# A change to a kernel

A Trainium2 kernel in raw Bass. Each change is traced through the code before it is run; then its result is given, and at the end why.

## The inputs

From the reference program:

~~~python
kernel_name = 'mk_xattn_seq_d2_seqx_r4_ddf4c1'
~~~

The reference program's inputs, by name, type and shape:

~~~text
x: float32 [4, 512, 256]
ctx_768: float32 [4, 1601, 192]
L0_xattn_Wq1: float32 [256, 1024]
L0_xattn_Wk1: float32 [256, 1024]
L0_xattn_Wv1: float32 [256, 1024]
L0_xattn_Wo1: float32 [1024, 256]
L0_xattn_bo1: float32 [256]
L0_xattn_Wq2: float32 [256, 1024]
L0_xattn_Wk2: float32 [192, 1024]
L0_xattn_Wv2: float32 [192, 1024]
L0_xattn_Wo2: float32 [1024, 256]
L0_xattn_bo2: float32 [256]
L0_xattn_Wp: float32 [256, 2048]
L0_xattn_bp: float32 [2048]
L0_xattn_Wf: float32 [1024, 256]
L0_xattn_bf: float32 [256]
L0_xattn_g1: float32 [256]
L0_xattn_b1: float32 [256]
L0_xattn_g2: float32 [256]
L0_xattn_b2: float32 [256]
L0_xattn_g3: float32 [256]
L0_xattn_b3: float32 [256]
L1_xattn_sq_w: float32 [256, 256]
L1_xattn_sk_w: float32 [256, 256]
L1_xattn_sv_w: float32 [256, 256]
L1_xattn_so_w: float32 [256, 256]
L1_xattn_so_b: float32 [256]
L1_xattn_cq_w: float32 [256, 256]
L1_xattn_ck_w: float32 [192, 256]
L1_xattn_cv_w: float32 [192, 256]
L1_xattn_co_w: float32 [256, 256]
L1_xattn_co_b: float32 [256]
L1_xattn_n1_g: float32 [256]
L1_xattn_n1_b: float32 [256]
L1_xattn_n2_g: float32 [256]
L1_xattn_n2_b: float32 [256]
L1_xattn_n3_g: float32 [256]
L1_xattn_n3_b: float32 [256]
L1_xattn_n4_g: float32 [256]
L1_xattn_n4_b: float32 [256]
L1_xattn_f1_w1: float32 [256, 1024]
L1_xattn_f1_b1: float32 [1024]
L1_xattn_f1_w2: float32 [1024, 256]
L1_xattn_f1_b2: float32 [256]
L1_xattn_f2_w1: float32 [256, 1024]
L1_xattn_f2_b1: float32 [1024]
L1_xattn_f2_w2: float32 [1024, 256]
L1_xattn_f2_b2: float32 [256]
~~~

## The kernel

This version passes the check below. Parts that the changes do not touch are left out, as marked.

~~~python
import math
from contextlib import ExitStack, suppress
from typing import Callable, NamedTuple
import concourse.bass as bass
from concourse import mybir
F32 = mybir.dt.float32
F32R = mybir.dt.float32r
ALU = mybir.AluOpType
ACT = mybir.ActivationFunctionType
AX = mybir.AxisListType
P = 128
B = 4
NQ = 512
DIM = 256
KT = DIM // P
CTX = 192
CROWS = 2 * P
CREST = CTX - P
SC = 1601
SCP = SC + 1
# ... lines 21 to 29 left out
        self.name, self.layer, self.keys, self.cross = name, layer, keys, cross
# ... lines 31 to 33 left out
        self.inner = HEADS * self.dh
        self.groups_b = HEADS // self.G
        self.NG = B * self.groups_b
        self.kp = keys + keys % 2
        self.NC = -(-keys // P)
# ... lines 39 to 74 left out
def words(ap):
    return ap.bitcast(F32) if ap.dtype == F32R else ap
class Program:
    def __init__(self, nc, ins, out, keep):
        self.nc, self.ins, self.out, self.keep = nc, ins, out, keep
        self.phase_sems, self.old_sems, self.handles, self.old_handles = ExitStack(), ExitStack(), [], []
        self.done_sems, self.done_handles = ExitStack(), []
        def dram(name, shape, dt):
            return nc.dram_tensor(name, shape, dt, kind="Internal").ap()
        self.x = dram("x_scratch", [B, P, KT, NQ], F32)
        self.q, self.k, self.v, self.o = {}, {}, {}, {}
        for a in (SELF0, CROSS0, SELF1, CROSS1):
            self.q[a.name] = [dram(f"q_{p}_{a.name}", [a.NG, a.rows, NQ], F32) for p in ("hi", "lo")]
            self.k[a.name] = [dram(f"k_{p}_{a.name}", [a.NG, a.rows, a.kp], F32) for p in ("hi", "lo")]
            self.v[a.name] = dram(f"v_{a.name}", [B, P, a.NC, a.groups_b * P], F32)
            self.o[a.name] = [dram(f"o_{p}_{a.name}", [a.NG, P, NQ], F32) for p in ("hi", "lo")]
        self.maxima = [dram(f"maxima{n}", [32, P], F32) for n in range(2)]
        self.inverse = [dram(f"inverse{n}", [32, P], F32) for n in range(2)]
        self.fill = dram("fill", [32, 2, CROSS1.kp], F32)
        self.vec = self.sbuf("vectors", [P, NVEC], F32)
        self.ones = self.sbuf("ones", [P, P], F32)
# ... lines 96 to 101 stand in the diff
        handle = self.phase_sems.enter_context(self.nc.semaphore(name))
        self.handles.append(handle)
        return handle
    def start_phase(self):
# ... lines 106 to 108 left out
        self.phase_sems, self.handles = ExitStack(), []
# ... lines 110 to 127 left out
def setup_phase(pr):
# ... lines 129 to 131 left out
    with ExitStack() as st:
        block = st.enter_context(nc.Block())
        @block.sync
        def _(sp):
            sp.dma_start(pr.vec[:], pr.ins["vec"]).then_inc(vec_loaded, 16)
            sp.wait_ge(vec_loaded, 16)
        @block.gpsimd
        def _(pool):
            nc.gpsimd.memset(pr.ones[:], 1.0)
            nc.gpsimd.memset(pr.mean_ones[:], 1.0 / DIM)
            nc.gpsimd.memset(pr.ident[:], 0.0).then_inc(const_step, 1)
            nc.gpsimd.memset(pr.den_pick[:], 0.0).then_inc(const_step, 1)
            pool.wait_ge(const_step, 2)
            nc.gpsimd.affine_select(out=pr.ident[:], in_=pr.ident[:], compare_op=ALU.not_equal, fill=1.0,
                                    base=0, pattern=[[-1, P]], channel_multiplier=1).then_inc(const_step, 1)
# ... lines 147 to 152 stand in the diff
    a = attn[0]
    cross = a.cross
    ko = after[0].groups_b if after else 0
    qt = a.inner // P
    kcols = [(0, NQ)] if not cross else [(0, 402), (402, 400), (802, 400), (1202, 400)]
    VH = 2
    vw = a.inner // VH
    LAST = B - 1
    NX = 1 if after else 2
    NZ = 1 if after else 2
    ND, NA = 4, 4
    SPL, VPL = 6, 4
    OP = 2
    qs = [("q", m) for m in range(qt)]
    ks = [("k", m) for m in range(qt * len(kcols))]
    vs = [("v", m) for m in range(a.NC * VH)]
    kvs = sorted(ks + vs, key=lambda step: (step[1] + 0.5) / len(ks if step[0] == "k" else vs))
# ... lines 170 to 172 left out
    def of(b, steps):
        return [(kind, m, b) for kind, m in steps] if 0 <= b < B else []
    front = [("after", 0), ("after", 1), ("residual", 0)]
    mean, var_, scale, shift = ([(kind, 0)] for kind in ("mean", "var", "scale", "shift"))
# ... lines 177 to 188 stand in the diff
    rooted, scaled = sem("rooted"), sem("scaled")
    z_hi_done, z_done, hi_done = sem("z_hi_done"), sem("z_done"), sem("hi_done")
    split_stored = [sem(f"split_stored{s}") for s in range(SPL)]
    v_stored = [sem(f"v_stored{s}") for s in range(VPL)]
    fill_step, fill_stored = sem("fill_step"), sem("fill_stored")
    with ExitStack() as st:
        def sb(what, shape, dt=F32):
            return st.enter_context(nc.sbuf_tensor(f"{name}_{what}", shape, dt))
        weights = []
        def weight(which, p, t, n):
# ... lines 199 to 218 stand in the diff
        v_sb = sb("v_sb", [P, VPL, a.inner])
# ... lines 220 to 228 stand in the diff
                 attn[5]: [qv_raw[:, t] for t in range(2 * NZ - 2, 2 * NZ)]}
        if after:
            rooms[after[1]] = [t[:].rearrange("p k n -> p (k n)") for t in (xc, sq)]
        pieces, split_by = [], {}
        for which, hi, lo, p, t, n in weights:
            src = pr.ins[which].rearrange("(t p) n -> p t n", p=p)
            step = 1024 // n
            for room, t0 in zip(rooms[which], range(0, t, step)):
                stacked = cross and which in attn[4:6] and t0 == 1
                raw = room[0:p, 0:step * n].rearrange("p (t n) -> p t n", t=step)
                pieces.append((src[:, t0:t0 + step], hi[:, t0:t0 + step], lo[:, t0:t0 + step], raw, stacked))
# ... lines 240 to 242 left out
        if after:
            parts = [[("load_o", n)] for n in range(ko // OP)]
# ... lines 245 to 255 left out
            steps += of(LAST, qs)
# ... lines 257 to 266 left out
        split_no = {step: n for n, step in enumerate(s for s in steps if s[0] in "qk")}
        def last_d(kinds, b):
            return max(d_no[s] for s in steps if s[0] in kinds and s[2] == b) + 1
        def last_a(b):
            return max(a_no[s] for s in steps if s[0] == "v" and s[2] == b) + 1
# ... lines 272 to 286 left out
        def product5(out, x_, xsl, y, ysl):
# ... lines 288 to 291 left out
            for n, (p_, r_) in enumerate(pairs):
# ... lines 293 to 295 left out
        def _(sp):
            def load_x(b):
                dst = x_from if after else x[b % NX]
                sp.dma_start(dst[:], x_in[b]).then_inc(x_loaded[b % NX], 16)
            def load_o(b):
                for h in range(2):
                    sp.dma_start(words(o[h][:]), pr.o[after[0].name][h][b * ko:(b + 1) * ko]
                                 .rearrange("g p n -> p g n")).then_inc(o_loaded, 16)
            def load_context(b):
                sp.dma_start(ctx_raw[:], pr.ins["ctx"][b]).then_inc(ctx_loaded, 16)
            def load_pieces(first, last):
                for _, i, _ in split(first, last):
                    sp.dma_start(pieces[i][3], pieces[i][0]).then_inc(w_raw[i], 16)
            def store_split(step, scr, m, c0, w):
                n, b = split_no[step], step[2]
                sp.wait_ge(d_read, d_no[step] + 1)
                for part, src in zip(scr, (sp_hi, sp_lo)):
# ... lines 313 to 321 stand in the diff
            else:
                load_x(0)
                load_pieces(None, attn[5])
                load_x(1)
            for step in steps:
                kind, m, b = step
                if kind == "load_o":
                    part = slice(m * OP, (m + 1) * OP)
                    for h in range(2):
                        sp.dma_start(words(o[h][:, part]), pr.o[after[0].name][h][part].rearrange("g p n -> p g n"))\
                            .then_inc(o_first[m], 16)
                    if m == len(o_first) - 1:
                        sp.wait_ge(w_split, split_by[attn[5]])
                        load_pieces(after[1], attn[3])
                elif kind == "after" and m == 1 and b < LAST:
                    sp.wait_ge(d_tile, d_no[step] + 1)
                    load_o(b + 1)
                elif kind == "residual":
                    sp.wait_ge(x_summed[0], KT * (b + 1))
                    sp.dma_start(x_out[b], x[0][:]).then_inc(x_stored[0], 16)
                    if b < LAST:
                        load_x(b + 1)
                elif kind == "context" and m == 1 and b < LAST:
                    sp.wait_ge(ctx_split, KT * (b + 1))
                    load_context(b + 1)
                elif kind == "mean" and not after and b + NX < B:
                    sp.wait_ge(centred, 2 * (b + 1))
# ... lines 349 to 354 stand in the diff
                    sp.wait_ge(a_read, a_no[step] + 1)
                    r = a.chunk_rows(m // VH)
                    sp.dma_start(pr.v[a.name][b, 0:r, m // VH, :], v_sb[0:r, v_slot(m, b), :])\
                        .then_inc(v_stored[v_slot(m, b)], 16)
# ... lines 359 to 364 left out
            for s in range(SPL):
                sp.wait_ge(split_stored[s], 32 * len(range(s, len(split_no), SPL)))
# ... lines 367 to 369 left out
        def _(pool):
            pr.clear_old(pool)
            if fill:
                pool.wait_ge(z_done, 2)
                nc.gpsimd.memset(fill_rows[:], 0.0).then_inc(fill_step, 1)
                for n, row in enumerate((15, 31)):
                    pool.wait_ge(fill_step, n + 1)
                    nc.gpsimd.affine_select(out=fill_rows[:], in_=fill_rows[:], compare_op=ALU.not_equal, fill=-1.0,
                                            base=-row, pattern=[[0, 2], [0, CROSS1.kp]],
                                            channel_multiplier=1).then_inc(fill_step, 1)
        @block.tensor
        def _(pe):
            def free_d(step):
                if d_no[step] >= ND:
                    pe.wait_ge(d_read, d_no[step] - ND + 1)
                return d_bank(step)
            def statistic(out, src):
                for kt in range(KT):
                    last = nc.tensor.matmul(out, pr.mean_ones[:], src[:, kt, :], start=(kt == 0), stop=(kt == KT - 1))
                last.then_inc(d_tile, 1)
            for step in steps:
# ... lines 391 to 405 left out
                elif kind == "after":
                    if m == 0:
                        pe.wait_ge(o_loaded, 32 * b)
                    product3(free_d(step), wo, (slice(m * P, (m + 1) * P),), o, (slice(None),), ko).then_inc(d_tile, 1)
                elif kind == "mean":
                    if after:
                        pe.wait_ge(x_summed[0], KT * (b + 1))
                    else:
                        pe.wait_ge(x_loaded[b % NX], 16 * (b // NX + 1))
# ... lines 415 to 418 left out
                elif kind in ("q", "k", "v"):
                    pe.wait_ge(w_split, split_by[attn["qkv".index(kind) + 3]])
                    if kind == "q" or not cross:
                        pe.wait_ge(z_done, b + 1)
                    else:
                        pe.wait_ge(ctx_split, KT * (b + 1))
# ... lines 425 to 435 left out
                    else:
                        if a_no[step] >= NA:
                            pe.wait_ge(a_read, a_no[step] - NA + 1)
# ... lines 439 to 447 left out
        def _(act):
            for step in steps:
                kind, m, b = step
                if kind == "piece":
                    act.wait_ge(w_raw[m], 16)
                    nc.scalar.copy(pieces[m][1], pieces[m][3]).then_inc(w_hi, 1)
                elif kind == "mean":
                    for n, half in enumerate(HALVES):
                        act.wait_ge(centred, 2 * b + n + 1)
                        nc.scalar.activation(sq[:, :, half], xc[:, :, half], ACT.Square).then_inc(squared, 1)
                elif kind == "scale":
                    for n, half in enumerate(HALVES):
                        act.wait_ge(inverted, 2 * b + n + 1)
                        nc.scalar.activation(var[:, half], var[:, half], ACT.Sqrt).then_inc(rooted, 1)
                elif kind == "shift":
                    if b < NZ:
                        act.wait_ge(w_split, len(pieces))
                    if b >= NZ:
                        act.wait_ge(d_tile, last_d("q" if cross else "qk", b - NZ))
                        if not cross:
                            act.wait_ge(a_tile, last_a(b - NZ))
# ... lines 469 to 474 left out
                elif kind == "context":
                    if m == 0:
                        act.wait_ge(ctx_loaded, 16 * (b + 1))
                        if b:
                            act.wait_ge(d_tile, last_d("k", b - 1))
                            act.wait_ge(a_tile, last_a(b - 1))
                    nc.scalar.copy(c[0][:, m], ctx_raw[:, m]).then_inc(ctx_hi_done, 1)
                elif kind in ("q", "k"):
# ... lines 483 to 486 left out
                    if n >= SPL:
                        act.wait_ge(split_stored[n % SPL], 32 * (n // SPL))
                    nc.scalar.copy(sp_hi[:, n % SPL, 0:w], d_bank(step)[:, 0:w]).then_inc(hi_done, 1)
                elif kind == "v":
# ... lines 491 to 495 left out
                    nc.scalar.copy(v_sb[0:r, n % VPL, hf * vw:(hf + 1) * vw], a_bank(step)[0:r]).then_inc(a_read, 1)
        @block.vector
        def _(dve):
            for step in steps:
# ... lines 500 to 503 left out
                if kind == "piece":
                    dve.wait_ge(w_hi, m + 1)
                    hi, lo, raw, stacked = pieces[m][1:]
# ... lines 507 to 509 left out
                    else:
                        nc.vector.tensor_tensor(lo, raw, hi.bitcast(F32), ALU.subtract).then_inc(w_split, 1)
                elif kind == "residual":
# ... lines 513 to 516 left out
                        dve.wait_ge(d_tile, d_no["after", t, b] + 1)
                        nc.vector.scalar_tensor_tensor(out=xb[:, t, :], in0=d_bank(("after", t, b)),
                                                       scalar=pr.vcol(after[2], t), in1=x_from[:, t, :],
                                                       op0=ALU.add, op1=ALU.add).then_inc(x_summed[0], 1)
                    dve.wait_ge(x_summed[0], KT * (b + 1))
                    dve.sem_inc(d_read, KT)
                elif kind == "mean":
# ... lines 524 to 532 left out
                    dve.sem_inc(d_read, 1)
                elif kind == "var":
                    nc.vector.tensor_scalar(var[:], d_bank(step), EPS, None, ALU.add).then_inc(d_read, 1)
                    dve.wait_ge(d_read, d_no[step] + 1)
                    for half in HALVES:
                        nc.vector.reciprocal(var[:, half], var[:, half]).then_inc(inverted, 1)
# ... lines 539 to 554 left out
                elif kind == "context":
                    dve.wait_ge(ctx_hi_done, KT * b + m + 1)
                    nc.vector.tensor_tensor(c[1][:, m], ctx_raw[:, m], c[0][:, m].bitcast(F32), ALU.subtract)\
                        .then_inc(ctx_split, 1)
                elif kind in ("q", "k"):
                    n, w = split_no[step], NQ if kind == "q" else k_place(m)[2]
                    dve.wait_ge(hi_done, n + 1)
                    nc.vector.tensor_tensor(sp_lo[:, n % SPL, 0:w], d_bank(step)[:, 0:w],
                                            sp_hi[:, n % SPL, 0:w].bitcast(F32), ALU.subtract).then_inc(d_read, 1)
# ... lines 564 to 580 left out
def narrow_slots(a):
    slots = 3 if a.cross else 4
    shapes = {"k_stack": [P, 2, a.kp], "q_stack": [P, 2, NQ], "v": [P, a.NC, P]}
    return [n % slots for n in range(a.NG - slots, a.NG)], shapes
def narrow_regions(a):
    order, shapes = narrow_slots(a)
# ... lines 587 to 593 left out
def feed_phase(pr, name, after, ff, attn=None, x_in=None, x_out=None, before=None):
# ... lines 595 to 598 left out
    cross = a is not None and a.cross
    ko = after[0].groups_b
    qt = a.inner // P if attn else 0
# ... lines 602 to 604 left out
    LAST = B - 1
# ... lines 606 to 644 left out
        return kind in ("after", "mean", "var", "q", "k", "out") or (kind == "gate" and geglu)
    def takes_a(kind):
        return kind in ("gate", "v")
    ND, NA = 4, 4
    GR = 2 if geglu else 3
    SPL = 4 if cross else 3
    VPL = 8 if cross else 4
    NR = 16 if before else 8
    NO = 2 if before and not cross else 1
    EARLY = 0
    OP = 2
# ... lines 656 to 661 left out
    def sem(what):
        return pr.sem(f"{name}_{what}")
# ... lines 664 to 666 left out
    o_first = [sem(f"o_first{n}") for n in range(ko // OP)]
    w_raw = [sem(f"w_raw{s}") for s in range(8 if not before else 11 if geglu else 10 if cross else 5)]
    ctx_loaded, ctx_hi_done, ctx_split = sem("ctx_loaded"), sem("ctx_hi_done"), sem("ctx_split")
    d_tile, d_read, a_tile, a_read = sem("d_tile"), sem("d_read"), sem("a_tile"), sem("a_read")
# ... lines 671 to 675 left out
    split_stored = [sem(f"split_stored{s}") for s in range(SPL)]
    v_stored = [sem(f"v_stored{s}") for s in range(VPL)]
    pad_done = sem("pad_done")
    with ExitStack() as st:
        room_at, room_ends = narrow_regions(before) if before and not geglu else ({}, {})
        region_of = {what: region for region, tiles in FEED_PLACES.get(name, {}).items() for what in tiles}
        def put(what, shape, dt, at):
            with ExitStack() as below:
                if at:
                    below.enter_context(nc.sbuf_tensor(f"{name}_below_{what}", [P, at // 4], F32))
                return below.enter_context(nc.sbuf_tensor(f"{name}_{what}", shape, dt))
        def sb(what, shape, dt=F32):
            if not before:
                return st.enter_context(nc.sbuf_tensor(f"{name}_{what}", shape, dt))
            if geglu:
                starts[what] = 1024 * WP_AT[what]
                return put(what, shape, dt, starts[what])
            region = region_of.get(what, "top")
            at = room_at[region]
            room_at[region] += tile_bytes(shape)
            assert room_at[region] <= room_ends[region], (name, what, region)
            starts[what] = at
            return put(what, shape, dt, at)
        starts = {}
        weights = []
        def weight(which, p, t, n):
            pair = [sb(f"{which}_{h}", [p, t, n], F32R) for h in ("hi", "lo")]
            weights.append((which, pair[0], pair[1], p, t, n))
            return pair
        wo = weight(after[1], P, ko, DIM)
        if cross:
            wk = weight(attn[4], P, KT, a.inner)
            wv = weight(attn[5], P, KT, a.inner)
        w1 = weight(ff[3], P, KT, FF * (1 + geglu))
        w2 = weight(ff[5], P, FT, DIM)
        if attn:
            wq = weight(attn[3], P, KT, a.inner)
            if not cross:
                wk = weight(attn[4], P, KT, a.inner)
                wv = weight(attn[5], P, KT, a.inner)
        o = [[sb(f"o{n}_{h}", [P, ko, NQ], F32R) for h in ("hi", "lo")] for n in range(1 if geglu else NO)]
        x = [sb(f"x{n}", [P, KT, NQ]) for n in range(2)]
        x_from = sb("x_from", [P, KT, NQ])
        xc, sq = sb("xc", [P, KT, NQ]), sb("sq", [P, KT, NQ])
        ud = sq
        var = sb("var", [P, NQ])
        z = [[sb(f"z{ln}_{h}", [P, KT, NQ], F32R) for h in ("hi", "lo")] for ln in range(1 + bool(attn))]
        ln_vectors = [x_[1:3] for x_ in (ff, attn) if x_]
        if not before:
            with nc.sbuf_tensor(f"{name}_w_raw", [P, NR, 1024], F32) as raw_rooms:
                pass
        u = [sb(f"u_{h}", [P, FT, NQ], F32R) for h in ("hi", "lo")]
# ... lines 728 to 734 left out
        if attn:
            sp_hi, sp_lo = sb("split_hi", [P, SPL, NQ], F32R), sb("split_lo", [P, SPL, NQ], F32R)
            v_sb = sb("v_sb", [P, VPL, a.groups_b * P])
            if cross:
                if not before:
                    with nc.sbuf_tensor(f"{name}_ctx_raw", [P, 2, SCP], F32) as ctx_raw:
                        pass
                c = [sb(f"c_{h}", [P, 2, SCP], F32R) for h in ("lo", "hi")][::-1]
                if before:
                    ctx_raw = put("ctx_raw", [P, 2, SCP], F32, starts["c_lo"])
# ... lines 745 to 754 left out
        for which, hi, lo, p, t, n in weights:
            src = pr.ins[which].rearrange("(t p) n -> p t n", p=p)
# ... lines 757 to 765 left out
        if before and geglu:
            EARLY = split_by[after[1]]
# ... lines 768 to 770 left out
        elif before:
            EARLY = split_by[attn[5]] if cross else len(pieces) - 1
# ... lines 773 to 816 left out
        split_no = {step: n for n, step in enumerate(s for s in steps if s[0] in "qk")}
# ... lines 818 to 848 left out
        def load_second(sp):
            load_o(sp, 1)
# ... lines 851 to 857 left out
        def rest_of_piece(dve, m):
            dve.wait_ge(w_hi, m + 1)
            hi, lo, stacked = pieces[m][1], pieces[m][2], pieces[m][6]
# ... lines 861 to 878 left out
        if before:
            n_early = split_by[ff[3]] if geglu else EARLY
            early, late = range(n_early), range(n_early, EARLY)
# ... lines 882 to 903 left out
        def _(sp):
            def load_x(b):
                sp.dma_start(x_from[:], x_in[b]).then_inc(x_loaded, 16)
            def load_context(b):
                sp.dma_start(ctx_raw[:], pr.ins["ctx"][b]).then_inc(ctx_loaded, 16)
# ... lines 909 to 915 left out
            def load_pieces(first, last):
                for _, i, _ in split(first, last):
                    if i >= NR:
                        sp.wait_ge(w_split, i - NR + 1)
                    sp.dma_start(raw_piece(i), pieces[i][0]).then_inc(w_raw[i % NR], 16)
# ... lines 921 to 1017 left out
                                last = nc.tensor.matmul(d_bank(("after", t, b)), wo[wi][:, kt, t * P:(t + 1) * P],
                                                        o[0][yi][:, kt], start=(kt + wi + yi == 0),
                                                        stop=(kt == ko - 1 and wi == 1))
# ... lines 1021 to 1082 left out
        def _(act):
# ... lines 1084 to 1091 left out
            for step in steps:
# ... lines 1093 to 1145 left out
                elif kind == "v":
# ... lines 1147 to 1151 left out
                    dst = v_sb[0:r, n % VPL, :].rearrange("p (h m) -> p h m", m=32)[:, :, 0:16]
                    src = a_bank(step)[0:r, 0:vw].rearrange("p (h m) -> p h m", m=16)
                    nc.scalar.copy(dst, src).then_inc(a_read, 1)
        @block.vector
        def _(dve):
# ... lines 1157 to 1160 left out
            for step in steps:
# ... lines 1162 to 1176 left out
                        dve.wait_ge(d_tile, d_no["after", t, b] + 1)
                        nc.vector.scalar_tensor_tensor(out=xb[:, t, :], in0=d_bank(("after", t, b)),
                                                       scalar=pr.vcol(after[2], t), in1=x_from[:, t, :],
                                                       op0=ALU.add, op1=ALU.add).then_inc(x_summed, 1)
# ... lines 1181 to 1231 left out
                elif kind in ("q", "k"):
                    n, w = split_no[step], NQ if kind == "q" else k_place(m)[2]
                    dve.wait_ge(hi_done, n + 1)
                    nc.vector.tensor_tensor(sp_lo[:, n % SPL, 0:w], d_bank(step)[:, 0:w],
                                            sp_hi[:, n % SPL, 0:w].bitcast(F32), ALU.subtract).then_inc(d_read, 1)
def attend_narrow(pr, name, a, block, ahead):
    nc = pr.nc
    pr.join_phase()
    NC, KP, S, NB, NG = a.NC, a.kp, a.keys, a.NB, a.NG
    SLOTS = 3 if a.cross else 4
# ... lines 1242 to 1250 left out
    LAST = a.chunk_rows(NC - 1)
# ... lines 1252 to 1271 left out
    def sem(what):
        return pr.sem(f"{name}_{what}")
    loaded = [sem(f"loaded{s}") for s in range(SLOTS)]
# ... lines 1275 to 1278 left out
    max_stored, row_loaded = ([sem(f"{what}{n}") for n in range(2)] for what in ("max_stored", "row_loaded"))
    st_done, exp_done, pv_done, pv_copied = sem("st_done"), sem("exp_done"), sem("pv_done"), sem("pv_copied")
    den_loaded, inv_loaded = ([sem(f"{what}{s}") for s in range(OS)] for what in ("den_loaded", "inv_loaded"))
# ... lines 1282 to 1288 left out
    with ExitStack() as st:
        def sb(what, shape, dt=F32):
            return st.enter_context(nc.sbuf_tensor(f"{name}_{what}", shape, dt))
        kst, qst, v = {}, {}, {}
        slot_order, shapes = narrow_slots(a)
        for s in slot_order:
            kst[s] = sb(f"k_stack{s}", shapes["k_stack"], F32R)
            qst[s] = sb(f"q_stack{s}", shapes["q_stack"], F32R)
# ... lines 1297 to 1313 left out
        def _(sp):
            def load_kq(n):
                s = n % SLOTS
                if n >= SLOTS:
                    sp.wait_ge(st_done, (n - SLOTS + 1) * E)
                k_hi, k_lo = (t[n].rearrange("(j x) s -> x j s", j=2) for t in pr.k[a.name])
                q_hi, q_lo = (t[n].rearrange("(j x) s -> x j s", j=2) for t in pr.q[a.name])
                for part, (k_, q_) in enumerate(((k_hi, q_hi), (k_lo, q_hi), (k_hi, q_lo))):
                    sp.dma_start(words(kst[s][part:P:4]), k_).then_inc(loaded[s], 16)
                    sp.dma_start(words(qst[s][part:P:4]), q_).then_inc(loaded[s], 16)
# ... lines 1324 to 1326 left out
            def load_v(n):
# ... lines 1328 to 1331 left out
                if full < NC:
                    sp.dma_start(v[s][0:LAST, full:NC, :], vs[0:LAST, full:NC, :]).then_inc(v_loaded[s], 16)
# ... lines 1334 to 1366 left out
            def store(n):
# ... lines 1368 to 1371 left out
                for dst, src in zip(pr.o[a.name], (o_hi, o_lo)):
                    sp.dma_start(dst[n], words(src[:, n % OS, :])).then_inc(o_stored[n % OS], 16)
# ... lines 1374 to 1385 left out
            def groups_done(n):
                sp.wait_ge(st_done, n * E)
                sp.wait_ge(pv_done, 2 * n * NC)
            for i in range(NG + 3):
                if not a.cross and i == NG - 1:
                    groups_done(NG - 2)
                    for stored in stored_by(a.groups_b):
                        sp.wait_ge(*stored)
                    ahead.load_first(sp)
                if a.cross:
# ... lines 1396 to 1400 left out
                    if i == NG - 1:
                        groups_done(NG - 1)
                        for stored in stored_by(2 * a.groups_b):
                            sp.wait_ge(*stored)
# ... lines 1405 to 1434 left out
        def _(pe):
# ... lines 1436 to 1439 left out
            def maxima(p0, p1):
                for g in range(2 * p0, 2 * p1):
                    i, j, t, nb, r = item_of(g)
                    if g % NI == 0:
                        pe.wait_ge(loaded[i % SLOTS], 16 * 6 * (i // SLOTS + 1))
# ... lines 1445 to 1452 left out
            def scores(i, ch, j):
# ... lines 1454 to 1456 left out
                for r in range(2):
# ... lines 1458 to 1461 left out
                    nc.tensor.matmul(ring[0:keys, n % BANKS, :], kst[i % SLOTS][rows, j, ch * P:ch * P + keys],
                                     qst[i % SLOTS][rows, j, :], start=True, stop=True).then_inc(st_done, 1)
# ... lines 1464 to 1497 left out
        def _(act):
            def fill_rows():
                for s in range(SLOTS):
                    act.dma_start(words(kst[s][3:P:4]), pr.fill[:, :, 0:KP]).then_inc(filled[s], 16)
                    act.dma_start(words(qst[s][3:P:4]), pr.fill[:, :, 0:NQ]).then_inc(filled[s], 16)
# ... lines 1503 to 1537 left out
        def _(dve):
# ... lines 1539 to 1564 left out
            def blocks(g0, g1):
                for g in range(g0, g1):
                    i, j, t, nb, r = item_of(g)
                    c = 8 * r + 4 * j + t
                    dst = blk_max[:, i % 2, c, nb:nb + 1] if NB > 1 else row_max[:, i % 2, c:c + 1]
                    dve.wait_ge(item_done, g + 1)
                    nc.vector.reduce_max(dst, ring[:, item_place(g) % BANKS, 0:a.blk], AX.X).then_inc(item_read, 1)
# ... lines 1572 to 1599 left out
def attend_then_feed(pr, attend, names, a, **feed):
    stage = feed_phase(pr, names[1], before=a, **feed)
    block, ahead = next(stage)
# ... lines 1603 to 1605 left out
def attend_wide(pr, name, a, block=None, ahead=None):
# ... lines 1607 to 1611 left out
    NC, NCP, KP, S, NB, NG = a.NC, a.NCP, a.kp, a.keys, a.NB, a.NG
    SLOTS = 3 if a.cross else 5
# ... lines 1614 to 1621 left out
    LAST = a.chunk_rows(NC - 1)
    NV = 1 + (LAST < P)
# ... lines 1624 to 1643 left out
    place = {block: n for n, block in enumerate(users)}
    def score_bank(e):
        return place[False, e] % BANKS
    def max_bank(g):
# ... lines 1648 to 1655 stand in the diff
    max_stored, row_loaded = ([sem(f"{what}{n}") for n in range(2)] for what in ("max_stored", "row_loaded"))
    st_done, exp_done, pv_done, pv_copied = sem("st_done"), sem("exp_done"), sem("pv_done"), sem("pv_copied")
    pool_sum, dve_sum, merged, den_done = sem("pool_sum"), sem("dve_sum"), sem("merged"), sem("den_done")
    sums_turned, inverted, inv_turned = sem("sums_turned"), sem("inverted"), sem("inv_turned")
    divided, o_hi_done, o_lo_done = sem("divided"), sem("o_hi_done"), sem("o_lo_done")
    o_stored = [sem(f"o_stored{s}") for s in range(OS)]
    def stored_by(groups):
        return [(o_stored[s], 32 * len(range(s, groups, OS))) for s in range(OS)]
    with ExitStack() as st:
# ... lines 1665 to 1674 stand in the diff
        chunk_sum = sb("chunk_sum", [P, CS, 2, NQ])
        blk_max = sb("blk_max", [P, 2, 8, NB]) if NB > 1 else None
        row_max, row_turned = sb("row_max", [P, 2, 32]), sb("row_turned", [P, 2, 32])
        den, inv_cols = sb("den", [P, NQ]), sb("inv_cols", [P, 16])
        o_raw = sb("o_raw", [P, 2, NQ])
        o_hi, o_lo = sb("o_hi", [P, OS, NQ], F32R), sb("o_lo", [P, OS, NQ], F32R)
        ring = st.enter_context(nc.psum_tensor(f"{name}_ring", [P, BANKS, BANK], F32))
        sums = st.enter_context(nc.psum_tensor(f"{name}_sums", [P, BANK], F32))
        pv = st.enter_context(nc.psum_tensor(f"{name}_pv", [P, BANK], F32))
        block = block or st.enter_context(nc.Block())
# ... lines 1685 to 1688 left out
            return prob[:, w % RC, h]
        @block.sync
        def _(sp):
            def load_kq(n):
# ... lines 1693 to 1710 stand in the diff
            def load_v(n):
                s, vs, full = n % SLOTS, v_of(n), NC - (LAST < P)
                if n >= SLOTS:
                    sp.wait_ge(pv_done, (n - SLOTS + 1) * NC)
                sp.dma_start(v[s][:, 0:full, :], vs[:, 0:full, :]).then_inc(v_loaded[s], 16)
                if full < NC:
                    sp.dma_start(v[s][0:LAST, full:NC, :], vs[0:LAST, full:NC, :]).then_inc(v_loaded[s], 16)
# ... lines 1718 to 1723 left out
            def load_maxima(n):
                sp.wait_ge(max_stored[n % 2], 16 * (n // 2 + 1))
                sp.dma_start(words(q2[n % SLOTS][64:65]), pr.maxima[n % 2][0:8].rearrange("(o h t) i -> o h (t i)", o=1, h=2))\
                    .then_inc(row_loaded[n % 2], 16)
            def store(n):
                sp.wait_ge(o_lo_done, n + 1)
                for dst, src in zip(pr.o[a.name], (o_hi, o_lo)):
                    sp.dma_start(dst[n], words(src[:, n % OS, :])).then_inc(o_stored[n % OS], 16)
# ... lines 1732 to 1739 stand in the diff
            load_maxima(0)
            load_second(1)
            load_v(1)
            if ahead:
                ahead.load_early(sp)
            for n in range(2, SLOTS - 1):
                load_kq(n)
                load_second(n)
                load_v(n)
            def groups_done(n):
                sp.wait_ge(st_done, n * E)
                sp.wait_ge(pv_done, n * NC)
            for i in range(NG + 3):
                if ahead and i == NG - 1:
                    groups_done(NG - 1)
                    for stored in stored_by(a.groups_b):
                        sp.wait_ge(*stored)
                    ahead.load_first(sp)
                elif ahead and i == NG:
                    groups_done(NG)
                    for stored in stored_by(2 * a.groups_b):
                        sp.wait_ge(*stored)
                    ahead.load_second(sp)
                if a.cross:
                    at(load_kq, i + SLOTS - 1)
                    at(load_second, i + SLOTS - 1)
# ... lines 1766 to 1768 left out
                    at(store, i - 1)
                else:
                    at(load_kq, i + SLOTS - 1)
# ... lines 1772 to 1777 stand in the diff
        @block.gpsimd
        def _(pool):
            pr.clear_old(pool)
            nc.gpsimd.memset(row_max[:], 0.0).then_inc(pad_set, 1)
            pool.wait_ge(pad_set, 1)
            for s in range(SLOTS):
                nc.gpsimd.memset(k2[s][64:65].bitcast(F32), -1.0).then_inc(minus_set, 1)
# ... lines 1785 to 1817 left out
        def _(pe):
# ... lines 1819 to 1823 left out
            def maxima(p0, p1):
                for p in range(p0, p1):
                    i, t, nb = pair_of(p)
                    if p % PAIRS == 0:
                        pe.wait_ge(loaded[i % SLOTS], 16 * 6 * (i // SLOTS + 1))
# ... lines 1829 to 1835 left out
            def scores(w, k, h):
                i, cp = divmod(w, NCP)
                s, ch, e = i % SLOTS, 2 * cp + k, step_of(i, cp, k, h)
                if cp == 0 and k == 0 and h == 0:
                    pe.wait_ge(loaded2[s], 32 * (i // SLOTS + 1))
# ... lines 1841 to 1880 left out
        def _(act):
# ... lines 1882 to 1901 left out
            def prob_free(w, h):
# ... lines 1903 to 1905 left out
                if one in pool_sums:
                    act.wait_ge(pool_sum, i * len(pool_sums) + pool_sums.index(one) + 1)
# ... lines 1908 to 1937 left out
        def _(dve):
# ... lines 1939 to 1946 left out
            def blocks(p0, p1):
                for p in range(p0, p1):
                    i, t, nb = pair_of(p)
                    for h in range(2):
                        g, c = 2 * p + h, 4 * h + t
                        dst = blk_max[:, i % 2, c, nb:nb + 1] if NB > 1 else row_max[:, i % 2, c:c + 1]
                        dve.wait_ge(item_done, g + 1)
                        nc.vector.reduce_max(dst, ring[:, max_bank(g), 0:a.blk], AX.X).then_inc(item_read, 1)
# ... lines 1955 to 2018 left out
        pr = Program(nc, ins, out, keep)
# ... lines 2020 to 2037 left out
def kernel(**inputs):
# ... lines 2039 to 2047 left out
    ctx = _np.zeros((B, SCP, CROWS), arr["ctx_768"].dtype)
# ... lines 2049 to 2062 left out
    ins = {n: nc.dram_tensor(n + "_in", t.shape, _mybir.dt.from_np(t.dtype), kind="ExternalInput").ap()
# ... lines 2064 to 2069 left out
~~~

## The check

Each version is built for the chip and then run in the instruction-level simulator with its race detector on. The run must end, and the outputs must be finite and agree with the reference within bounds. A version can fail by a data race, a semaphore race, a deadlock, NaN or inf, wrong values, a read of memory that it has not written, or a refusal by the build. The simulator fills memory that was never written with NaN and refuses most reads of bytes that still belong to an earlier tile.

## Change 1, to the kernel above

~~~diff
--- before.py
+++ after.py
@@ -96,6 +96,9 @@
         self.mean_ones = self.sbuf("mean_ones", [P, P], F32)
         self.ident = self.sbuf("ident", [P, P], F32)
         self.den_pick = self.sbuf("den_pick", [P, 4], F32)
+        early = {"a0": ("loaded", "loaded_second"), "p1": ("w_raw0", "w_raw1", "ctx"), "a1": ("loaded", "loaded_second")}
+        self.early = {stage: [keep.enter_context(nc.semaphore(f"early_{stage}_{what}")) for what in whats]
+                      for stage, whats in early.items()}
     def sbuf(self, name, shape, dt):
         return self.keep.enter_context(self.nc.sbuf_tensor(name, shape, dt))
     def sem(self, name):
@@ -147,6 +150,39 @@
             nc.gpsimd.affine_select(out=pr.den_pick[:], in_=pr.den_pick[:], compare_op=ALU.not_equal, fill=1.0,
                                     base=-16, pattern=[[-32, 4]], channel_multiplier=1).then_inc(const_step, 1)
             pool.wait_ge(const_step, 4)
+RAW_AT = 46 * 1024
+def raw_ahead(pr, name):
+    with ExitStack() as below:
+        below.enter_context(pr.nc.sbuf_tensor(f"{name}_below_raw", [P, RAW_AT // 4], F32))
+        return [below.enter_context(pr.nc.sbuf_tensor(f"{name}_{what}", [P, 2, n], F32))
+                for what, n in (("k_raw_ahead", 1024), ("ctx_raw_ahead", SCP))]
+def wide_slots(a):
+    slots = 3 if a.cross else 5
+    shapes = {"k_stack": ([P, 2, a.kp], F32R), "q_stack": ([P, 2, NQ], F32R), "k_second": ([65, 2, a.kp], F32R),
+              "q_second": ([65, 2, NQ], F32R), "v": ([P, a.NC, P], F32)}
+    return [n % slots for n in range(a.NG - slots, a.NG)] if a.cross else list(range(slots)), shapes
+def first_slot(pr, name, a):
+    order, shapes = wide_slots(a)
+    with ExitStack() as below:
+        for s in order:
+            what_for = f"{name}_{{}}0" if s == 0 else f"{name}_below_{{}}{s}"
+            tiles = [below.enter_context(pr.nc.sbuf_tensor(what_for.format(what), shape, dt))
+                     for what, (shape, dt) in shapes.items()]
+            if s == 0:
+                pr.first_slot = tiles
+                return tiles
+def load_stacks(sp, pr, a, n, k_stack, q_stack, loaded):
+    (k_hi, k_lo), q_hi = (t[n] for t in pr.k[a.name]), pr.q[a.name][0][n]
+    for h in range(2):
+        for half, part in enumerate((k_hi, k_lo) if h == 0 else (k_lo, k_hi)):
+            sp.dma_start(words(k_stack[64 * half:64 * half + 64, h]), part[64 * h:64 * h + 64]).then_inc(loaded, 16)
+    for half in range(2):
+        sp.dma_start(words(q_stack[64 * half:64 * half + 64]), q_hi.rearrange("(h r) s -> r h s", h=2))\
+            .then_inc(loaded, 16)
+def load_seconds(sp, pr, a, n, k_second, q_second, loaded2):
+    k_hi, q_lo = pr.k[a.name][0][n], pr.q[a.name][1][n]
+    for dst, src in ((k_second, k_hi), (q_second, q_lo)):
+        sp.dma_start(words(dst[0:64]), src.rearrange("(h r) s -> r h s", h=2)).then_inc(loaded2, 16)
 def wide_projection(pr, name, attn, x_in, after=None, x_out=None, fill=False):
     nc = pr.nc
     pr.start_phase()
@@ -177,12 +213,13 @@
     context = [("context", 0), ("context", 1)]
     def sem(what):
         return pr.sem(f"{name}_{what}")
-    w_raw = [sem(f"w_raw{s}") for s in range(8)]
+    w_raw = (pr.early[name][:2] if after else []) + [sem(f"w_raw{s}") for s in range(2 if after else 0, 8)]
     w_hi, w_split = sem("w_hi"), sem("w_split")
     x_loaded, x_stored, x_summed = ([sem(f"{what}{n}") for n in range(NX)] for what in
                                     ("x_loaded", "x_stored", "x_summed"))
     o_first, o_loaded = [sem(f"o_first{n}") for n in range(ko // OP)], sem("o_loaded")
-    ctx_loaded, ctx_hi_done, ctx_split = sem("ctx_loaded"), sem("ctx_hi_done"), sem("ctx_split")
+    ctx_loaded = pr.early[name][2] if after else None
+    ctx_hi_done, ctx_split = sem("ctx_hi_done"), sem("ctx_split")
     d_tile, d_read, a_tile, a_read = sem("d_tile"), sem("d_read"), sem("a_tile"), sem("a_read")
     HALVES = [slice(0, NQ // 2), slice(NQ // 2, NQ)]
     centred, squared, inverted = sem("centred"), sem("squared"), sem("inverted")
@@ -199,20 +236,32 @@
             pair = [sb(f"{which}_{h}", [p, t, n], F32R) for h in ("hi", "lo")]
             weights.append((which, pair[0], pair[1], p, t, n))
             return pair
-        if not after:
+        def row_tiles():
+            return sb("xc", [P, KT, NQ]), sb("sq", [P, KT, NQ]), sb("var", [P, NQ])
+        stacks_ahead = first_slot(pr, "a1" if after else "a0", a)
+        if after:
+            x = [sb("x0", [P, KT, NQ])]
+            xc, sq, var = row_tiles()
+            sp_hi, sp_lo = sb("split_hi", [P, SPL, NQ], F32R), sb("split_lo", [P, SPL, NQ], F32R)
+            k_raw, ctx_raw = pr.raw_ahead
+            wo = weight(after[1], P, ko, DIM)
+            sb("ctx_raw_room", [P, 2, SCP])
+            c = [sb(f"c_{h}", [P, 2, SCP], F32R) for h in ("hi", "lo")]
+            wk = weight(attn[4], P, KT, a.inner)
+            wv = weight(attn[5], P, KT, a.inner)
             wq = weight(attn[3], P, KT, a.inner)
-        wk = weight(attn[4], P, KT, a.inner)
-        wv = weight(attn[5], P, KT, a.inner)
-        if after:
-            wo = weight(after[1], P, ko, DIM)
+            by_use = [attn[4], attn[5], after[1], attn[3]]
+            weights.sort(key=lambda weight_: by_use.index(weight_[0]))
+        else:
             wq = weight(attn[3], P, KT, a.inner)
-        x = [sb(f"x{n}", [P, KT, NQ]) for n in range(NX)]
-        xc, sq = sb("xc", [P, KT, NQ]), sb("sq", [P, KT, NQ])
+            wk = weight(attn[4], P, KT, a.inner)
+            wv = weight(attn[5], P, KT, a.inner)
+            x = [sb(f"x{n}", [P, KT, NQ]) for n in range(NX)]
+            xc, sq, var = row_tiles()
+            with nc.sbuf_tensor(f"{name}_k_raw", [P, 2, 1024], F32) as k_raw:
+                pass
+            sp_hi, sp_lo = sb("split_hi", [P, SPL, NQ], F32R), sb("split_lo", [P, SPL, NQ], F32R)
         ud = sq
-        var = sb("var", [P, NQ])
-        with nc.sbuf_tensor(f"{name}_k_raw", [P, 2, 1024], F32) as k_raw:
-            pass
-        sp_hi, sp_lo = sb("split_hi", [P, SPL, NQ], F32R), sb("split_lo", [P, SPL, NQ], F32R)
         with nc.sbuf_tensor(f"{name}_qv_raw", [P, 2 * NZ, 1024], F32) as qv_raw:
             pass
         z = [[sb(f"z{n}_{h}", [P, KT, NQ], F32R) for h in ("hi", "lo")] for n in range(NZ)]
@@ -220,9 +269,6 @@
         if after:
             x_from = sb("x_from", [P, KT, NQ])
             o = [sb(f"o_{h}", [P, ko, NQ], F32R) for h in ("hi", "lo")]
-        if cross:
-            ctx_raw = sb("ctx_raw", [P, 2, SCP])
-            c = [sb(f"c_{h}", [P, 2, SCP], F32R) for h in ("hi", "lo")]
         fill_rows = sb("fill_rows", [32, 2, CROSS1.kp]) if fill else None
         ps = st.enter_context(nc.psum_tensor(f"{name}_ps", [P, ND + NA, BANK], F32))
         rooms = {attn[3]: [qv_raw[:, t] for t in range(2)], attn[4]: [k_raw[:, t] for t in range(2)],
@@ -313,9 +359,15 @@
                     flat = part.rearrange("(b g) r s -> b (g r) s", b=B)
                     sp.dma_start(flat[b, m * P:(m + 1) * P, c0:c0 + w], words(src[:, n % SPL, 0:w]))\
                         .then_inc(split_stored[n % SPL], 16)
+            def load_ahead():
+                stored = 1 + max(n for step, n in split_no.items() if step[2] == 0)
+                for s in range(SPL):
+                    sp.wait_ge(split_stored[s], 32 * len(range(s, stored, SPL)))
+                k_stack, q_stack, k_second, q_second, _ = stacks_ahead
+                loaded, loaded2 = pr.early["a1" if after else "a0"]
+                load_stacks(sp, pr, a, 0, k_stack, q_stack, loaded)
+                load_seconds(sp, pr, a, 0, k_second, q_second, loaded2)
             if after:
-                load_pieces(None, attn[4])
-                load_context(0)
                 load_pieces(attn[4], attn[5])
                 load_x(0)
                 load_pieces(attn[5], after[1])
@@ -349,6 +401,12 @@
                     load_x(b + NX)
                 elif kind == "q":
                     store_split(step, pr.q[a.name], m, 0, NQ)
+                    if b == LAST and after and m == 1:
+                        sp.wait_ge(d_read, last_d("k", LAST))
+                        sp.wait_ge(a_read, last_a(LAST))
+                        load_ahead()
+                    elif b == LAST and not after and m == qt - 1:
+                        load_ahead()
                 elif kind == "k":
                     store_split(step, pr.k[a.name], *k_place(m))
                 elif kind == "v" and m % VH == VH - 1:
@@ -1648,8 +1706,8 @@
         return place[True, g] % BANKS
     def sem(what):
         return pr.sem(f"{name}_{what}")
-    loaded = [sem(f"loaded{s}") for s in range(SLOTS)]
-    loaded2 = [sem(f"loaded_second{s}") for s in range(SLOTS)]
+    loaded = pr.early[name][:1] + [sem(f"loaded{s}") for s in range(1, SLOTS)]
+    loaded2 = pr.early[name][1:] + [sem(f"loaded_second{s}") for s in range(1, SLOTS)]
     v_loaded = [sem(f"v_loaded{s}") for s in range(SLOTS)]
     minus_set, pad_set = sem("minus_set"), sem("pad_set")
     item_done, item_read, max_done, turned = sem("item_done"), sem("item_read"), sem("max_done"), sem("turned")
@@ -1665,10 +1723,12 @@
         def sb(what, shape, dt=F32):
             return st.enter_context(nc.sbuf_tensor(f"{name}_{what}", shape, dt))
         kst, qst, k2, q2, v = {}, {}, {}, {}, {}
-        for s in (n % SLOTS for n in range(NG - SLOTS, NG)):
-            kst[s], qst[s] = sb(f"k_stack{s}", [P, 2, KP], F32R), sb(f"q_stack{s}", [P, 2, NQ], F32R)
-            k2[s], q2[s] = sb(f"k_second{s}", [65, 2, KP], F32R), sb(f"q_second{s}", [65, 2, NQ], F32R)
-            v[s] = sb(f"v{s}", [P, NC, P])
+        order, shapes = wide_slots(a)
+        if not ahead:
+            k_raw, ctx_raw = pr.raw_ahead = raw_ahead(pr, "p1")
+        for s in order:
+            made = [sb(f"{what}{s}" if s else f"{what}_room", *kind) for what, kind in shapes.items()]
+            kst[s], qst[s], k2[s], q2[s], v[s] = made if s else pr.first_slot
         prob = sb("prob", [P, RC, 2, 2, BANK])
         prob_sum = sb("prob_sum", [P, 2, 2, BANK])
         CS = 1 if a.cross else 2
@@ -1693,18 +1753,10 @@
                 s = n % SLOTS
                 if n >= SLOTS:
                     sp.wait_ge(st_done, (n - SLOTS + 1) * E)
-                (k_hi, k_lo), q_hi = (t[n] for t in pr.k[a.name]), pr.q[a.name][0][n]
-                for h in range(2):
-                    for half, part in enumerate((k_hi, k_lo) if h == 0 else (k_lo, k_hi)):
-                        sp.dma_start(words(kst[s][64 * half:64 * half + 64, h]), part[64 * h:64 * h + 64])\
-                            .then_inc(loaded[s], 16)
-                for half in range(2):
-                    sp.dma_start(words(qst[s][64 * half:64 * half + 64]), q_hi.rearrange("(h r) s -> r h s", h=2))\
-                        .then_inc(loaded[s], 16)
+                load_stacks(sp, pr, a, n, kst[s], qst[s], loaded[s])
             def load_second(n):
-                s, k_hi, q_lo = n % SLOTS, pr.k[a.name][0][n], pr.q[a.name][1][n]
-                for dst, src in ((k2[s], k_hi), (q2[s], q_lo)):
-                    sp.dma_start(words(dst[0:64]), src.rearrange("(h r) s -> r h s", h=2)).then_inc(loaded2[s], 16)
+                s = n % SLOTS
+                load_seconds(sp, pr, a, n, k2[s], q2[s], loaded2[s])
             def v_of(n):
                 columns = slice(n % a.groups_b * P, (n % a.groups_b + 1) * P)
                 return pr.v[a.name][n // a.groups_b][:, :, columns]
@@ -1732,8 +1784,6 @@
             def at(step, n):
                 if 0 <= n < NG:
                     step(n)
-            load_kq(0)
-            load_second(0)
             load_kq(1)
             load_v(0)
             store_maxima(0)
@@ -1772,6 +1822,13 @@
                     at(load_second, i + SLOTS - 1)
                     at(load_v, i + SLOTS - 1)
                     at(store, i - 3)
+                if not ahead and i == NG - 1:
+                    groups_done(29)
+                    w_raw0, w_raw1, ctx_loaded = pr.early["p1"]
+                    src = pr.ins["L0_xattn_Wk2"].rearrange("(t p) n -> p t n", p=P)
+                    for t, w_raw in enumerate((w_raw0, w_raw1)):
+                        sp.dma_start(k_raw[:, t:t + 1], src[:, t:t + 1]).then_inc(w_raw, 16)
+                    sp.dma_start(ctx_raw[:], pr.ins["ctx"][0]).then_inc(ctx_loaded, 16)
             if not ahead:
                 for stored in stored_by(NG):
                     sp.wait_ge(*stored)
~~~

### Trace

1. Hunks in order.
- `Program.__init__`: seven kept semaphores in `pr.early`, for stages a0, p1 and a1.
- New helpers: `raw_ahead` (tiles from 47104 bytes), `wide_slots`, `first_slot`, `load_stacks`, `load_seconds`.
- `wide_projection` semaphores: in p1, `w_raw[0:2]` and `ctx_loaded` come from `pr.early`.
- Its SBUF order: p1 is permuted, `k_raw` and `ctx_raw` come from `pr.raw_ahead`, and `weights` is sorted.
- SP: `load_ahead` is added; p1 loses `load_pieces(None, attn[4])` and `load_context(0)`.
- SP, "q" steps: `load_ahead` is called at b = LAST.
- `attend_wide`: slot 0 uses `pr.first_slot` and the early semaphores, and the slot order for a0 becomes 0..4.
- `attend_wide` SP: loads of group 0 are removed; at i = NG-1 the p1 raw weights and context are loaded.

2. Shapes. `k_raw` is `[P, 2, 1024]` and is filled with `src[:, t:t+1]`, so `a.inner` is 1024, qt = 8, `groups_b` = 8 and NG = 32. For a0, kp = 512. Its slot takes 4096 (k) + 4096 (q) + 4096 (k second) + 4096 (q second) + 2048 (v) = 18432 bytes. For a1, kp = 1602 and NC = 13: 12816 + 4096 + 12816 + 4096 + 6656 = 40480 of tile bytes, 40512 with alignment.

3. Do the addresses agree between stages? `first_slot` runs in p0 before any phase tile, so `a0_k_stack0` starts at offset 0 above the kept tiles. In a0 the order is 0..4, so the `_room` tiles of slot 0 reserve the same bytes. For a1 the order is 29%3, 30%3, 31%3 = 2, 0, 1, so slot 0 begins at 40512 in both. With `before`, `put` closes its stack at once and moves no base. `pr.first_slot` is set for a1 only when p1 is built, after a0 used its own. They match.

4. Does p0's `load_ahead` overwrite live data? It writes offsets 0 to 16384; v is not loaded. In p0 the first tiles are `wq` hi and lo, 8192 each: exactly 0 to 16384. It runs at b = 3, m = 7, after `store_split`, whose `sp.wait_ge(d_read, d_no[step] + 1)` means the last q product was read by VectorE, through d_tile and hi_done. TensorE matmuls complete in program order, so every `wq` read is over. `wk` starts at 16384 and is untouched.

5. Is DRAM group 0 complete when read? `stored` covers every q and k split of b = 0, and each slot is waited at `32 * len(range(s, stored, SPL))`. Could a later store fill the count early, the hazard the Trainium skill's DMA page gives for two DMAs sharing one semaphore? ScalarE writes a slot again only after `act.wait_ge(split_stored[n % SPL], 32 * (n // SPL))`, so the next pair on that semaphore is issued only after the earlier pair landed. The count is sound.

6. p1 layout in bytes: x0 0, xc 4096, sq 8192, var 12288, sp_hi 14336, sp_lo 26624, wo hi 38912, wo lo 47104, `ctx_raw_room` 55296, c hi 68128, c lo 80960, wk 93792. `raw_ahead` gives k_raw 47104 to 55296 and ctx_raw 55296 to 68112, so k_raw is exactly wo lo and ctx_raw is exactly its room. The p1 tiles are the old ones permuted, so, alignment padding aside, the total does not grow.

7. Does wo lo overwrite k_raw before it is consumed? Pieces sort as Wk 0, 1; Wv 2, 3; wo 4, 5; Wq 6, 7. VectorE writes wo lo at piece 4 after `dve.wait_ge(w_hi, m + 1)` with m = 4, so ScalarE's copies of pieces 0 and 1 are complete. VectorE's own reads of k_raw come earlier on its queue; the Trainium skill calls that queue strict FIFO, with the next op starting only after the pipe empties. It warns about read-after-write on one engine and is silent on a write after a read. The stacked branch is in left-out lines; nothing printed breaks the order.

8. Is k_raw/ctx_raw space free in a0? Slots there begin at 18432·s. k_raw at 47104 lies in slot 2 (36864 to 55296), from k_second2 to v2. ctx_raw lies in slot 3 (55296 to 73728), to 68112. The last users are group 27 for slot 2 and 28 for slot 3. The code waits `groups_done(29)`, which is st_done 29·E and pv_done 29·NC, so groups 0 to 28 have finished both scores and PV. Row 64 of k2 and q2 is written before those scores. No group 32 or 33 exists to refill them. SP's pending work at i = 31 is only late stores, so the wait does not block what it needs.

9. Do p1's waits get their counts? w_raw0 and w_raw1 get 16 each, and the removed `load_pieces(None, attn[4])` would have done the same for i = 0, 1. ctx_loaded gets 16, and `act.wait_ge(ctx_loaded, 16 * (b + 1))` continues with `load_context(b + 1)`. These semaphores are not in `handles`, each is used by one stage, and no printed clear touches them. The key `L0_xattn_Wk2` in `pr.ins` is defined in left-out lines.

10. p1's `load_ahead` at b = 3, m = 1 writes 40512 to 74368: part of wo hi, wo lo, ctx_raw and the start of c hi.

11. Could those waits deadlock SP? If k or v steps of b = 3 followed q m = 1, SP would withhold the split stores they need. The printed `steps += of(LAST, qs)` adds the last q steps as a trailing group; the lines around it are left out. On the printed text k and v come first.

12. Counts in a0 and a1. `load_stacks` raises loaded by 4 + 2 DMAs = 96, which matches `16 * 6 * (i // SLOTS + 1)` at i = 0. `load_seconds` gives 32 against `32 * (i // SLOTS + 1)`. The Pool memset of `k2[s][64:65]` touches partition 64, while the early DMA writes `dst[0:64]`, so they are disjoint even if the DMA is still in flight. The v load of slot 0 remains as `load_v(0)`.

13. Forecast: no printed line leads to a failure. The riskiest access is p1's early write of a1's slot 0 over c hi and wo; it is closed by `sp.wait_ge(a_read, last_a(LAST))` with the k wait beside it. Residual doubt lies in the left-out step order and the input key. A pass is expected.

Verdict before the run: it passes the check (chance of passing: 80 in 100).

### Result

The version passed the check.

## Why change 1 passed

A near version read memory that it had not written, or went out of bounds:

~~~text
RuntimeError: Attempt to read data for sbuf tensor a0_q_stack0 (id: 41) accessed memory that's potentially conflicting with
  - p0_ahead_q_stack0 (line 168, 
~~~

From that version to this one:

~~~diff
--- before.py
+++ after.py
@@ -166,7 +166,9 @@
     with ExitStack() as below:
         for s in order:
-            tiles = [below.enter_context(pr.nc.sbuf_tensor(f"{name}_ahead_{what}{s}", shape, dt))
+            what_for = f"{name}_{{}}0" if s == 0 else f"{name}_below_{{}}{s}"
+            tiles = [below.enter_context(pr.nc.sbuf_tensor(what_for.format(what), shape, dt))
                      for what, (shape, dt) in shapes.items()]
             if s == 0:
+                pr.first_slot = tiles
                 return tiles
 def load_stacks(sp, pr, a, n, k_stack, q_stack, loaded):
@@ -237,12 +239,12 @@
         def row_tiles():
             return sb("xc", [P, KT, NQ]), sb("sq", [P, KT, NQ]), sb("var", [P, NQ])
-        stacks_ahead = first_slot(pr, name, a)
+        stacks_ahead = first_slot(pr, "a1" if after else "a0", a)
         if after:
             x = [sb("x0", [P, KT, NQ])]
             xc, sq, var = row_tiles()
             sp_hi, sp_lo = sb("split_hi", [P, SPL, NQ], F32R), sb("split_lo", [P, SPL, NQ], F32R)
-            k_raw, _ = raw_ahead(pr, name)
+            k_raw, ctx_raw = pr.raw_ahead
             wo = weight(after[1], P, ko, DIM)
-            ctx_raw = sb("ctx_raw", [P, 2, SCP])
+            sb("ctx_raw_room", [P, 2, SCP])
             c = [sb(f"c_{h}", [P, 2, SCP], F32R) for h in ("hi", "lo")]
             wk = weight(attn[4], P, KT, a.inner)
@@ -1723,7 +1725,9 @@
         kst, qst, k2, q2, v = {}, {}, {}, {}, {}
         order, shapes = wide_slots(a)
-        k_raw, ctx_raw = raw_ahead(pr, name)
+        if not ahead:
+            k_raw, ctx_raw = pr.raw_ahead = raw_ahead(pr, "p1")
         for s in order:
-            kst[s], qst[s], k2[s], q2[s], v[s] = (sb(f"{what}{s}", *kind) for what, kind in shapes.items())
+            made = [sb(f"{what}{s}" if s else f"{what}_room", *kind) for what, kind in shapes.items()]
+            kst[s], qst[s], k2[s], q2[s], v[s] = made if s else pr.first_slot
         prob = sb("prob", [P, RC, 2, 2, BANK])
         prob_sum = sb("prob_sum", [P, 2, 2, BANK])
~~~

The easiest place to break is the handover of tiles between stages. p0's `load_ahead` fills group 0's stacks before a0 exists, and a0 must read them without loading them again. Equal addresses are not enough. The rule, from the message and the stated check, is that most reads of bytes still belonging to one tile through another are refused.

The near version made one set of tiles named `{name}_ahead_{what}{s}` in `first_slot` and another in `attend_wide`. The DMA wrote `p0_ahead_q_stack0`, then a0 read `a0_q_stack0`, and the message names exactly that pair. In this version `pr.first_slot = tiles` keeps the handles, and `kst[s], qst[s], k2[s], q2[s], v[s] = made if s else pr.first_slot` reads through them. The `_room` tiles only reserve the bytes. `pr.raw_ahead` shares `k_raw` and `ctx_raw` between a0 and p1 in the same way; the message does not show whether the near version's raw pair would also have been refused (not run).

The bytes must also be free. p0's stacks cover 0 to 16384, which is exactly `wq`, after its last read. a0's raw loads wait on `groups_done(29)`. p1's stacks wait on `last_d("k", LAST)` and `last_a(LAST)`.

On a chip. No chip run of this version is shown, and a pass in the simulator leaves that open.

The trace in hindsight. Steps 4, 8 and 10 decided it: their recounted ranges and waits close the overwrites. Step 3 stopped at equal addresses and never asked whether writer and reader use one tile, the risk the near run exposes.

Step 7 is false in "with the next op starting only after the pipe empties": the Trainium skill's VectorE page adds that a next op that is not held starts earlier. Step 9 is false in "each is used by one stage": a0 raises p1's three semaphores and p1 waits on them.

Step 9's key and step 11's order rested on left-out lines; the pass settles these doubts for the simulator.

To carry over. When a load moves into an earlier stage, check that the later stage reads through the very tile object the load wrote, besides checking that the addresses match and the earlier tenants are finished.
